# A change to a kernel

A Trainium2 kernel in raw Bass. Each change is traced through the code before it is run; then its result is given, and at the end why.

## The inputs

From the reference program:

~~~python
kernel_name = 'mk_audio_tower_d2_tok_audfeat512_r4_f5960c'
~~~

The reference program's inputs, by name, type and shape:

~~~text
x: float32 [16, 375, 128]
L0_tok_Wl: float32 [124, 128]
L0_tok_bl: float32 [124]
L0_tok_bias: float32 [128]
L0_tok_Wc: float32 [512, 128, 31]
L0_tok_bc: float32 [512]
L0_tok_W2: float32 [128, 512]
L0_tok_b2: float32 [128]
L0_attn_gamma: float32 [128]
L0_attn_beta: float32 [128]
L0_attn_w_qkv: float32 [1536, 128]
L0_attn_b_qkv: float32 [1536]
L0_attn_w_pos: float32 [512, 128]
L0_attn_w_out: float32 [128, 512]
L0_attn_b_out: float32 [128]
L0_attn_u_bias: float32 [8, 64]
L0_attn_v_bias: float32 [8, 64]
L0_ffn_gate_w: float32 [8, 128]
L0_ffn_w1: float32 [8, 256, 128]
L0_ffn_w2: float32 [8, 128, 256]
L0_ffn_sg_gate: float32 [256, 128]
L0_ffn_sg_up: float32 [256, 128]
L0_ffn_sg_down: float32 [128, 256]
L1_attn_w_in: float32 [384, 128]
L1_attn_b_in: float32 [384]
L1_attn_w_out: float32 [128, 128]
L1_attn_b_out: float32 [128]
L1_ffn_gate_w: float32 [64, 128]
L1_ffn_gate_b: float32 [64]
L1_ffn_w1: float32 [64, 128, 64]
L1_ffn_w3: float32 [64, 128, 64]
L1_ffn_w2: float32 [64, 64, 128]
~~~

## The kernel

This version passes the check below. Parts that the changes do not touch are left out, as marked.

~~~python
from contextlib import ExitStack
import numpy as np
import concourse.bass as bass
from concourse import mybir
F32 = mybir.dt.float32
F16 = mybir.dt.float16
BF16 = mybir.dt.bfloat16
U32 = mybir.dt.uint32
ALU = mybir.AluOpType
ACT = mybir.ActivationFunctionType
AX = mybir.AxisListType
B, T, C = 16, 375, 128
TAPS = 31
TOK = T - TAPS + 1
J = 3
A = TOK // J
# ... lines 17 to 20 left out
TW = TT + TAPS - 1
TP = TILES * TT
BROW = TW * HEADS_T
HID = 512
OC = HID // 128
H0, DH = 8, 64
E0, F0 = 8, 256
E1, F1, CAP = 64, 64, 256
# ... lines 29 to 34 stand in the diff
ALPHA = 1.6732632423543772848170429916717
LAMBDA = 1.0507009873554804934193349852946
EPS = 1e-5
UNITS = H0 * J
NE = 8
FILLS = 8
NHID = 2 * (E0 + 1)
PAIRS = H0 // 2
# ... lines 43 to 50 left out
PRODUCTS = [(0, (0, 1, 2, 3)), (2, (0, 2)), (1, (0, 1)), (4, (2, 3)), (3, (1, 3)),
            (5, (0,)), (6, (2,)), (7, (1,)), (8, (3,))]
GROUPS = [(0, 1), (2, 3), (4,), (5, 6), (7, 8)]
NPROD = len(PRODUCTS)
# ... lines 55 to 80 left out
def unit(u):
# ... lines 82 to 160 left out
    for r, use in enumerate(PROJ):
# ... lines 162 to 182 left out
    for use, t in uses:
# ... lines 184 to 189 left out
    for use, _ in uses:
# ... lines 191 to 193 left out
BANKS = 5
# ... lines 195 to 198 left out
C_USES = [("group", o, n) for o in range(OC) for n in range(len(GROUPS))] + [("w2", r) for r in range(2)]
# ... lines 200 to 221 left out
def pair_of(x):
    return x // 2 if isinstance(x, int) else Index(x.reg, x.off // 2, 1)
def parity(x):
    return (x if isinstance(x, int) else x.off) % 2
# ... lines 226 to 228 left out
        at = lambda n: back(b, -n) if have(n) else None
        self.b, self.parity = b, parity(b)
# ... lines 231 to 234 left out
        self.before = "first" if isinstance(b, int) and b == 1 else "full"
# ... lines 236 to 238 left out
def build(nc, dram, out, per):
    ctx = ExitStack()
    totals, named = {}, {}
    def sb(name, shape, dt=F32):
        return ctx.enter_context(nc.sbuf_tensor(name, shape, dt))
    class Signal:
        def __init__(self, name, each=1, by=1, primed=0):
            self.h, self.name, self.by, self.primed = ctx.enter_context(nc.semaphore(name)), name, by, primed
            self.each = each if each else per.get(name, 1)
            named[name] = self
        def at(self, b, k):
            return times(b, self.each * self.by) + (k + self.primed) * self.by
    with ctx:
        ident = sb("ident", [128, 128])
# ... lines 253 to 289 left out
        tokens = sb("tokens", [A, J])
# ... lines 291 to 375 left out
        gsum = sb("gsum", [A, J])
# ... lines 377 to 383 left out
        rows = [sb(f"rows{i}", [A, J, ROW]) for i in range(2)]
        sc = sb("sc", [A, J, E1])
# ... lines 386 to 391 left out
        mr = sb("mr", [A, J, E1])
        sel = sb("sel", [A, J, E1], BF16)
        carry = sb("carry", [A, E1])
        pos = sb("pos", [A, J, E1])
        slot_i = [sb(f"slot_i{i}", [A, J * 8], U32) for i in range(2)]
        W = [ctx.enter_context(nc.psum_tensor(f"W{i}", [128, 512], F32)) for i in range(BANKS)]
        L = ctx.enter_context(nc.psum_tensor("L", [128, 512], F32))
        Cb = [ctx.enter_context(nc.psum_tensor(f"Cb{i}", [128, 512], F32)) for i in range(2)]
        s_first = ctx.enter_context(nc.semaphore("logit_weights_loaded"))
        s_tokw = ctx.enter_context(nc.semaphore("tok_weights_loaded"))
        s_curw = ctx.enter_context(nc.semaphore("layer_weights_loaded"))
        s_stage = [ctx.enter_context(nc.semaphore(f"conv_stage_loaded{i}")) for i in range(3)]
        s_pad = ctx.enter_context(nc.semaphore("pads_zeroed"))
        s_zero = ctx.enter_context(nc.semaphore("band_zeroed"))
        s_held = ctx.enter_context(nc.semaphore("pool_held"))
        s_bandz = ctx.enter_context(nc.semaphore("band_dram_zeroed"))
        s_sum = ctx.enter_context(nc.semaphore("filter_sums_ready"))
        s_hi = ctx.enter_context(nc.semaphore("conv_hi_ready"))
        s_lo = ctx.enter_context(nc.semaphore("conv_lo_ready"))
        s_store = [ctx.enter_context(nc.semaphore(f"filters_stored{i}")) for i in range(SETUP_RING)]
        s_ident = ctx.enter_context(nc.semaphore("half_identity_ready"))
        s_set = ctx.enter_context(nc.semaphore("setup_dve_step"))
        s_pos = ctx.enter_context(nc.semaphore("setup_pos_ready"))
        s_posu = ctx.enter_context(nc.semaphore("setup_pos_used"))
        s_bias = ctx.enter_context(nc.semaphore("score_biases_ready"))
        s_off = ctx.enter_context(nc.semaphore("score_offsets_ready"))
        s_setup = ctx.enter_context(nc.semaphore("setup_done"))
        s_split = ctx.enter_context(nc.semaphore("split_weights_loaded"))
        s_whi = ctx.enter_context(nc.semaphore("layer_hi_ready"))
        s_vb = ctx.enter_context(nc.semaphore("value_bias_projected"))
        s_fill = ctx.enter_context(nc.semaphore("slots_emptied"))
# ... lines 423 to 438 left out
        xh_ready = [Signal("xh_ready"), Signal("late_xh_ready", 2), Signal("mix_xh_ready")]
# ... lines 440 to 462 left out
        y_added = Signal("y_added", E0 + 1)
# ... lines 464 to 472 left out
        step_main = Signal("dve_step_main", None)
        step_mix = Signal("dve_step_mix", None)
        step_late = Signal("dve_step_late", None)
        step_tok = Signal("dve_step_tok", None)
        rows_sent = [Signal(f"rows_sent{i}", J * 8, 16, primed=1 - i) for i in range(2)]
# ... lines 478 to 489 left out
        step_conv = Signal("dve_step_conv", None)
        step_seq = Signal("dve_step_phases", None)
# ... lines 492 to 502 left out
        def wait_freed(eng, ro, use):
# ... lines 504 to 516 left out
            sig = named[name]
            eng.wait_ge(sig.h, sig.at(back(ro.b, ago + behind), k))
# ... lines 519 to 531 left out
        filters_d = nc.dram_tensor("filters_dram", (CHUNKS, C, 2 * KT * 128), F16, kind="Internal").ap()
        band_skew = [bass.AP(tensor=band_d.tensor, offset=r * TILES * TT * BROW,
                             ap=[[BROW + HEADS_T, TT], [TT * BROW, TILES], [1, LK]]) for r in range(2)]
        band_rows = [band_d[r].rearrange("i t n -> t i n") for r in range(2)]
        first_loads = [(wlT, dram["wlT"]), (tok_bl, dram["tok_bl"].partition_broadcast(TT)),
                       (tok_mask, dram["tok_mask"])]
        tok_loads = [(ident, dram["ident"]), (tok_bias, dram["tok_bias"]), (conv_b, dram["conv_b"]),
                     (w2T, dram["w2T"]), (b2, dram["b2"].partition_broadcast(A))]
        layer_loads = [(beta, dram["beta"]),
                       (q_b, dram["q_b"]), (k_b, dram["k_b"]), (v_b, dram["v_b"]), (peT, dram["peT"]), (wposT, dram["wposT"]), (woT, dram["woT"]), (bo, dram["bo"].partition_broadcast(A)),
                       (gate0T, dram["gate0T"]), (w2eT, dram["w2eT"]),
                       (sdT, dram["sdT"]), (winT, dram["winT"]),
                       (bin_row, dram["bin_row"].partition_broadcast(A)),
                       (bo1, dram["bo1"].partition_broadcast(A)),
                       (gate1_b, dram["gate1_b"].partition_broadcast(A)), (tri_f, dram["tri"])]
        prime_loads = [(slot_base, dram["slot_base"]), (uv, dram["uv"]), (tokens, dram["tokens"]),
                       (gamma, dram["gamma"]), (kvmask, dram["kvmask"]), (wo1T, dram["wo1T"]),
                       (gate1T, dram["gate1T"]), (bin_col, dram["bin_col"])]
        def ap(x):
            return x if isinstance(x, bass.AP) else x.ap()
        areas = [area_k[:, :], qv[:, :], area_h[:, :]]
        used = [0] * 3
        def carve(area, n):
            used[area] += n
            assert used[area] <= areas[area].shape[1]
            return areas[area][:, used[area] - n:used[area]]
        e_rows = [carve(0, 2 * ROW).rearrange("p (c n) -> p c n", c=2) for _ in range(NE)]
        e_w13 = [carve(0, 2 * F1) for _ in range(NE)]
        e_w2 = [carve(0, C)[0:F1, :] for _ in range(NE)]
        e_y = [carve(1, 2 * C).rearrange("p (c n) -> p c n", c=2) for _ in range(NE)]
        e_idx = [carve(1, 2).bitcast(U32) for _ in range(NE)]
        e_xT = [carve(1, CAP) for _ in range(2)]
# ... lines 564 to 570 stand in the diff
        t_th = Signal("t_tanh", NE)
        t_s = Signal("t_step", None)
        t_h = Signal("t_h_ready", NE)
        t_yps = Signal("t_y_full", NE)
        t_y = Signal("t_y_ready", NE)
        t_out = [Signal(f"t_added{i}", 2, 16, primed=1) for i in range(NE)]
        t_sum = ctx.enter_context(nc.semaphore("sums_joined"))
        sum_rows = -(-(NTOK + CAP) // CAP) * CAP
        odd_d = nc.dram_tensor("odd_sum_dram", (sum_rows, C), F32, kind="Internal").ap()
        sums = [out, odd_d]
        up_bank = W[3:] + Cb
# ... lines 582 to 585 left out
        def filter_of(i, half):
            o, (_, phase) = i // NPROD, PRODUCTS[i % NPROD]
            if len(phase) == 4:
                return f_p
            if phase in ((0, 2), (1, 3)):
                return f_ab[:, :, phase[0] * 128:(phase[0] + 1) * 128]
            if len(phase) == 2:
                return f_cd[:, :, phase[0] * 64:phase[0] * 64 + 128]
            return phases[STAGE_OF[o]][:, :, phase[0], :]
# ... lines 595 to 597 left out
        def wait_filter(eng, i):
            o, phase = i // NPROD, PRODUCTS[i % NPROD][1]
            if len(phase) == 1:
                wait_raw(eng, o)
            else:
                eng.wait_ge(s_sum, 3 * o + (3 if phase in ((0, 1), (2, 3)) else 2))
# ... lines 604 to 608 left out
        def _(sp):
            def load_turned(tb):
                if not (isinstance(tb, int) and tb == 0):
                    sp.wait_ge(lg_full.h, lg_full.at(back(tb, 1), 1))
                src = bass.AP(tensor=xTp.tensor, offset=times(tb, C * TP), ap=[[TP, C], [1, TP]])
                sp.dma_start(x_T[:, :], src).then_inc(xT_loaded.h, 16)
            def load_windows(tb):
                if not (isinstance(tb, int) and tb == 0):
                    sp.wait_ge(tok_full.h, tok_full.at(back(tb, 1), len(TOK_USE)))
                src = bass.AP(tensor=xpad.tensor, offset=times(tb, (TP + 30) * C),
                              ap=[[C, TW], [TT * C, TILES], [1, C]])
                sp.dma_start(x_win[:, :, :], src).then_inc(xw_loaded.h, 16)
            def write_bands(tb):
                sp.wait_ge(taps_ready.h, taps_ready.at(tb, 1))
                sp.dma_start(band_skew[parity(tb)], lg[:, :, :]).then_inc(band_out.h, 16)
            def read_band(tb, t):
                if t == 0:
                    sp.wait_ge(band_out.h, band_out.at(tb, 1))
                if t >= 2:
                    sp.wait_ge(tok_full.h, tok_full.at(tb, 1 + TOK_USE.index(f"bT{t - 2}")))
                sp.dma_start(band[:, t % 2, :], band_rows[parity(tb)][:, t, :]).then_inc(band_in[t % 2].h, 16)
            load_turned(0)
            for dst, src in first_loads:
                sp.dma_start(ap(dst) if not isinstance(dst, bass.AP) else dst, src).then_inc(s_first, 16)
            sp.wait_ge(s_zero, 1)
            for rows_d in band_rows:
                for t in range(0, TILES, 2):
                    sp.dma_start(rows_d[:, t:t + 2, :], band[:, :, :]).then_inc(s_bandz, 16)
            load_windows(0)
            load_turned(1)
            for dst, src in tok_loads:
                sp.dma_start(ap(dst) if not isinstance(dst, bass.AP) else dst, src).then_inc(s_tokw, 16)
            load_turned(2)
            sp.wait_ge(s_bandz, 64)
# ... lines 643 to 664 left out
            every_batch(sp, iteration)
            def load_rows(pr, i):
                sp.dma_start(e_rows[i], slots_e[pr * NE + i]).then_inc(t_load[i].h, 16)
            def load_weights(pr, i):
                e = pr * NE + i
                sp.dma_start(e_w13[i][:, 0:F1], dram["w1e"][e]).then_inc(t_load[i].h, 16)
                sp.dma_start(e_w13[i][:, F1:], dram["w3e"][e]).then_inc(t_load[i].h, 16)
                sp.dma_start(e_w2[i], dram["w2e"][e]).then_inc(t_load[i].h, 16)
            slots_e = slots_d.rearrange("(e c p) n -> e p c n", c=2, p=128)
# ... lines 674 to 681 stand in the diff
                for i in range(NE):
                    sp.wait_ge(t_y.h, t_y.at(pr - 1, i + 1))
                    load_rows(pr, i)
                    load_weights(pr, i)
        @block.gpsimd
        def _(pool):
            pool.memset(minus_half[:, :], -0.5)
# ... lines 689 to 691 left out
            def load_raw(o):
                pool.dma_start(stage[STAGE_OF[o]][:, 0:TAPS * 128], dram["wc"][o]).then_inc(s_stage[STAGE_OF[o]], 16)
            pool.wait_ge(s_bandz, 64)
            load_raw(0)
            for sig, (dst, src) in zip(t_out, prime_loads):
                pool.dma_start(ap(dst), src).then_inc(sig.h, 16)
            pool.dma_start(out[NTOK:, :], dram["empty_slots"][:, 0:C]).then_inc(h3_stored.h, 16)
# ... lines 699 to 706 left out
            for name in "wqT", "wkT", "wvT", "w1T", "sgT", "suT":
                n = dram[name].shape[1]
                pool.dma_start(w_stage[:, at:at + n], dram[name]).then_inc(s_split, 16)
                at += n
            def empty_slots(n):
                first = n * (E1 // FILLS)
                ins = pool.dma_start(slots_d.rearrange("(e s) n -> e (s n)", e=E1)[first:first + E1 // FILLS, :],
                                     dram["empty_slots"].rearrange("s n -> (s n)").unsqueeze(0)
# ... lines 715 to 717 left out
                else:
                    ins.then_inc(rows_sent[0].h, 16)
# ... lines 720 to 733 left out
            def add_expert(f, e):
                pool.wait_ge(y_scaled.h, y_scaled.at(f, e + 1))
                pool.tensor_tensor(h1[:, :], h1[:, :], xh[2][:, :, :].rearrange("p j c -> p (j c)"), ALU.add)\
                    .then_inc(y_added.h, 1)
            def scatter(b, first, n):
                pool.wait_ge(rows_ready.h, rows_ready.at(b, 1))
                hold()
                for m in range(first, first + n):
                    pool.indirect_dma_start(
                        out=slots_d, out_offset=bass.IndirectOffsetOnAxis(ap=slot_i[parity(b)][:, m:m + 1], axis=0),
                        in_=rows[parity(b)][:, m // 8, :], in_offset=None, bounds_check=SLOTS - 1, oob_is_err=False)\
                        .then_inc(rows_sent[parity(b)].h, 16)
            SENDS = J * 8
            def iteration(ro):
# ... lines 748 to 759 left out
                if ro.send is not None:
                    store_rows(ro.send)
                    if isinstance(ro.send, int) and ro.send == 0:
                        pool.wait_ge(s_fill, 16 * (FILLS - 1))
                        pool.wait_ge(rows_sent[0].h, 16)
                        pool.wait_ge(h3_stored.h, 16)
                for e in range(E0):
# ... lines 767 to 770 left out
                    if ro.send is not None:
                        scatter(ro.send, e * SENDS // E0, SENDS // E0)
# ... lines 773 to 778 left out
                if ro.next is not None:
                    power(ro.next, 1, 0)
            power(0, 1, 0)
            every_batch(pool, iteration)
            store_rows(B - 2)
            scatter(B - 2, 0, 4)
            power(B - 1, 1, 1)
            scatter(B - 2, 4, 10)
# ... lines 787 to 793 stand in the diff
                pool.wait_ge(t_y.h, t_y.at(pr, i + 1))
                if i >= 2:
                    pool.wait_ge(t_out[i - 2].h, t_out[i - 2].at(pr, 2))
                else:
                    pool.wait_ge(t_out[i + NE - 2].h, t_out[i + NE - 2].at(pr, 0))
                hold()
                for c in range(2):
                    pool.indirect_dma_start(
                        out=sums[i % 2], out_offset=bass.IndirectOffsetOnAxis(ap=e_idx[i][:, c:c + 1], axis=0),
                        in_=e_y[i][:, c, :], in_offset=None, bounds_check=NTOK + CAP - 1, oob_is_err=True,
                        compute_op=ALU.add).then_inc(t_out[i].h, 16)
            with pool.Fori(0, E1 // NE) as pr:
                for i in range(NE):
                    add_rows(pr, i)
            for i in range(NE):
                pool.wait_ge(t_out[i].h, t_out[i].at(E1 // NE - 1, 2))
            wide = 2048
            flat = lambda x: x[0:NTOK, :].rearrange("t c -> (t c)").rearrange("(r n) -> r n", n=wide)
# ... lines 812 to 814 left out
        def _(pe):
            def mm(o, l, r, start=True, stop=True):
                return pe.matmul(o, l, r, start=start, stop=stop)
# ... lines 818 to 849 left out
            def conv(k, begin, end):
                first_pair = isinstance(k, int) and k == 0
                for n in range(begin, end):
# ... lines 853 to 857 left out
                    if n == 0 or WORK[n - 1][1] != i:
                        if GROUPS[g][0] == i:
                            at = C_USES.index(("group", o, g))
                            if at >= 2:
                                _, was, which = C_USES[at - 2]
# ... lines 863 to 899 left out
            def late(b, unit, tb):
# ... lines 901 to 903 left out
                if use == "ln3":
# ... lines 905 to 908 left out
                    else:
                        pe.wait_ge(y_ready.h, y_ready.at(B - 1, TILES))
                    pe.wait_ge(xh_ready[1].h, xh_ready[1].at(b, 1))
# ... lines 912 to 937 left out
                elif use == "ln4":
                    pe.wait_ge(xh_ready[1].h, xh_ready[1].at(b, 2))
# ... lines 940 to 952 left out
            def step(ro, use, what):
                bank, full, _ = bank_of(ro, use)
# ... lines 955 to 1035 left out
            def iteration(ro):
                if ro.a is not None:
                    pe.wait_ge(xh_ready[0].h, xh_ready[0].at(ro.a, 1))
                    step(ro, ("ln", 1), lambda w: turn(w, xh[0]))
                conv_at(ro, 0)
                if ro.f is not None:
                    pe.wait_ge(o_ready.h, o_ready.at(ro.f, PAIRS))
                    if ro.before == "first":
                        for sig, n, m in zip(w_full, W_PER, W_AT["first"][1]):
                            if n > m:
                                pe.sem_inc(sig.h, n - m)
# ... lines 1047 to 1051 left out
                for r, use in enumerate(PROJ):
# ... lines 1053 to 1055 left out
                    if ro.f is not None and r == ro.order.ln2:
                        pe.wait_ge(xh_ready[2].h, xh_ready[2].at(ro.f, 1))
# ... lines 1058 to 1098 left out
            def positions():
                pe.wait_ge(s_curw, 16 * len(layer_loads))
                pe.wait_ge(lg_taken.h, lg_taken.at(4, 1))
                for g in range(H0 // 2):
                    mm(W[g][:, 0:TOK], wposT[:, g * 128:(g + 1) * 128], peT).then_inc(s_pos, 1)
                for c in range(4):
                    last = mm(W[4][0:A, 0:C], v_b[:, c:c + 1].to_broadcast((128, A)), woT[:, c, :],
                              start=(c == 0), stop=(c == 3))
                last.then_inc(s_vb, 1)
            def score_offsets(first):
                pe.wait_ge(s_posu, PAIRS)
                for h in range(first, first + PAIRS):
# ... lines 1111 to 1113 left out
                    mm(W[h % PAIRS][0:A, 0:TOK], vmu[half, g:g + 1].to_broadcast((DH, A)), posb[g][half, :]).then_inc(s_pos, 1)
            for c in range(CHUNKS):
# ... lines 1116 to 1122 left out
                conv(0, FIRST_OF[c], FIRST_OF[c + 1])
            score_offsets(0)
            for r in range(2):
                tok_out(0, r)
            score_offsets(PAIRS)
            pe.wait_ge(s_setup, 1)
            pe.wait_ge(s_off, H0)
            pe.wait_ge(s_ident, 1)
            every_batch(pe, iteration)
            for n in range(LATE_PARTS):
# ... lines 1133 to 1141 stand in the diff
                if i >= 4:
                    pe.wait_ge(t_h.h, t_h.at(pr, i - 3))
                mm(up_bank[i % 4][0:F1, 0:CAP], e_w13[i][:, 0:F1], e_xT[i % 2])
                mm(up_bank[i % 4][0:F1, CAP:], e_w13[i][:, F1:], e_xT[i % 2]).then_inc(t_hps.h, 1)
            def expert_down(pr, i):
                pe.wait_ge(t_h.h, t_h.at(pr, i + 1))
                if i >= 2:
                    pe.wait_ge(t_y.h, t_y.at(pr, i - 1))
                for c in range(2):
                    last = mm(y_bank[i % 2][:, c * C:(c + 1) * C], e_h[i % 4][:, c * 128:(c + 1) * 128], e_w2[i])
                last.then_inc(t_yps.h, 1)
            def experts(pr, lag):
                for i in range(0, NE + lag, 2):
                    for k in i, i + 1:
                        if k < NE:
# ... lines 1157 to 1160 left out
                    for k in i, i + 1:
                        if k < NE:
                            expert_up(pr, k)
            experts(0, 2)
            with pe.Fori(1, E1 // NE) as pr:
                experts(pr, 4)
        @block.scalar
        def _(act):
# ... lines 1169 to 1171 left out
            def tok_band(tb, n):
                act.wait_ge(tok_full.h, tok_full.at(tb, 1 + n))
                t = n // 2
                if n == 0 and not (isinstance(tb, int) and tb < 2):
                    act.wait_ge(y_split.h, y_split.at(back(pair_of(tb), 1), 1))
# ... lines 1177 to 1233 left out
            def late(b, unit):
# ... lines 1235 to 1237 left out
                act.activation(sc[:, :, :], L[0:A, 0:J * E1], ACT.Exp, scale=-1.0).then_inc(gate1_exp.h, 1)
# ... lines 1239 to 1243 left out
            def scaled(ro, e):
# ... lines 1245 to 1247 left out
                else:
                    act.wait_ge(y_added.h, y_added.at(ro.f, e))
# ... lines 1250 to 1318 left out
            def copy_positions(g):
# ... lines 1320 to 1322 left out
                act.activation(posb[g], W[g][:, 0:TOK], ACT.Identity, bias=k_b[:, g:g + 1], scale=WS).then_inc(s_posu, 1)
            def copy_offsets(first):
# ... lines 1325 to 1327 left out
                for h in range(first, first + PAIRS):
                    act.wait_ge(s_pos, PAIRS + h + 1)
                    act.activation(offset_of[:, h, :], W[h % PAIRS][0:A, 0:TOK], ACT.Copy).then_inc(s_off, 1)
            tok_exp(0)
            act.wait_ge(s_tokw, 16 * len(tok_loads))
            act.activation(ident_h[:, :], ident[0:A, 0:A], ACT.Copy).then_inc(s_ident, 1)
# ... lines 1334 to 1349 left out
            for dst, src in layer_loads:
                act.dma_start(ap(dst) if not isinstance(dst, bass.AP) else dst, src).then_inc(s_curw, 16)
# ... lines 1352 to 1375 left out
            for n in range(LATE_PARTS):
                late(B - 1, n)
            def expert_xT(pr, i):
                act.wait_ge(t_xps.h, t_xps.at(pr, i + 1))
                act.activation(e_xT[i % 2], W[i % 2][:, 0:CAP], ACT.Copy).then_inc(t_xT.h, 1)
            def expert_tanh(pr, i):
                act.wait_ge(t_hps.h, t_hps.at(pr, i + 1))
                act.activation(e_th[i % 4], up_bank[i % 4][0:F1, 0:CAP], ACT.Tanh, scale=0.5).then_inc(t_th.h, 1)
            def experts(pr):
                for i in range(0, NE, 2):
# ... lines 1386 to 1390 left out
            with act.Fori(1, E1 // NE) as pr:
                experts(pr)
        @block.vector
        def _(dve):
            class Chain:
                def __init__(self, sig):
                    self.sig, self.b, self.n = sig, 0, 0
                def start(self, b):
                    self.b, self.n = b, 0
                def link(self, ins):
                    self.n += 1
# ... lines 1402 to 1409 stand in the diff
            def tok_softmax(nb, part):
                if part == 0:
                    tok.start(nb)
                    dve.wait_ge(lg_full.h, lg_full.at(nb, 1))
                    if not (isinstance(nb, int) and nb == 0):
                        dve.wait_ge(band_out.h, band_out.at(nb, 0))
                    dve.tensor_tensor(lg[:, :, :], logits_bank(nb)[0:TT, 0:TILES * LK].rearrange("p (i n) -> p i n", i=TILES),
                                      tok_mask[:, :, :], ALU.add).then_inc(lg_taken.h, 1)
                    dve.wait_ge(lg_taken.h, lg_taken.at(nb, 1))
                    tok.link(dve.tensor_reduce(flat(lmax), by_head, AX.X, ALU.max))
                elif part == 1:
                    dve.tensor_tensor(by_head, by_head, over_taps(lmax), ALU.subtract).then_inc(lg_sub.h, 1)
                elif part == 2:
                    dve.wait_ge(lg_exp.h, lg_exp.at(nb, 1))
                    tok.link(dve.tensor_reduce(flat(lsum), by_head, AX.X, ALU.add))
                    tok.link(dve.reciprocal(lsum[:, :], lsum[:, :]))
                else:
                    dve.tensor_tensor(by_head, by_head, over_taps(lsum), ALU.mult).then_inc(taps_ready.h, 1)
            def phases_of_y(k, part):
                now, later = y_phases[:, :, :, 0:ML], y_phases[:, :, :, 1:ML + 1]
                two = lambda x: x.to_broadcast((C, 2, 2, ML))
                if part == 0:
                    phase.start(k)
                    first = 2 * k if isinstance(k, int) else Index(k.reg, 2 * k.off, 2)
                    for r in range(2):
                        dve.wait_ge(y_ready.h, y_ready.at(back(first, -r), TILES))
                    dve.tensor_tensor(seq_of[1][1], now[:, 1:3], two(now[:, 3:4]), ALU.subtract)
                    dve.tensor_tensor(seq_of[2][1], later[:, 0:2], two(now[:, 3:4]), ALU.subtract)
                elif part == 1:
                    phase.link(dve.tensor_tensor(dif, y_phases[:, 0:3:2, :, 0:ML + 1],
                                                 y_phases[:, 1:2, :, 0:ML + 1].to_broadcast((C, 2, 2, ML + 1)), ALU.subtract))
# ... lines 1441 to 1510 left out
            def norm_rows(b, n, src, g):
# ... lines 1512 to 1516 left out
                ins.then_inc(xh_ready[g].h, 1)
            def split_x(dst, x, link, ready):
                link(dve.tensor_copy(dst[:, 0, :], x[:, :]))
                dve.tensor_tensor(dst[:, 1, :], x[:, :], dst[:, 0, :], ALU.subtract).then_inc(ready.h, 1)
# ... lines 1521 to 1531 left out
            def late(b, unit):
# ... lines 1533 to 1543 left out
                elif unit == 1:
                    norm_var(1, link)
                elif unit == 2:
# ... lines 1547 to 1551 left out
                elif use == "q1":
                    dve.tensor_tensor(qT1, L[:, 0:TOK].rearrange("c (j a) -> c j a", j=J),
                                      bin_col[:, :].unsqueeze(2).to_broadcast((C, J, A)), ALU.add)\
# ... lines 1555 to 1559 left out
                elif use == "kv":
                    dve.tensor_tensor(kv, L[:, 0:C], kvmask[:, :], ALU.mult).then_inc(kv_ready.h, 1)
                elif use == "g":
                    dve.tensor_copy(G, L[:, 0:C]).then_inc(g_ready.h, 1)
                    h2v = h2[:, :].rearrange("p (j c) -> p j c", j=J)
                    link(dve.tensor_tensor(h2v, h2v, bo1[:, :].unsqueeze(1).to_broadcast((A, J, C)), ALU.add))
                elif use == "out1":
                    dve.wait_ge(h3_stored.h, h3_stored.at(b, 0))
                    dve.tensor_tensor(h3[:, :], L[0:A, 0:J * C], h2[:, :], ALU.add).then_inc(h3_ready.h, 1)
                elif unit == 10:
                    dve.wait_ge(h3_ready.h, h3_ready.at(b, 1))
                    norm_sums(h3[:, :], 1, link)
                    norm_var(1, link)
                elif unit == 12:
                    if not (isinstance(b, int) and b < 2):
                        dve.wait_ge(rows_sent[parity(b)].h, rows_sent[parity(b)].at(pair_of(b), 0))
# ... lines 1576 to 1581 stand in the diff
                    link(dve.reciprocal(sc[:, :, :], sc[:, :, :]))
                    link(dve.tensor_tensor(ss3, sc[:, :, :], gate1_b[:, :].unsqueeze(1).to_broadcast((A, J, E1)), ALU.add))
                elif unit == 16:
                    dve.tensor_tensor(tlo[:, :, :], ss[:, :, 0:4], ss[:, :, 4:8], ALU.min)
                    link(dve.tensor_tensor(thi[:, :, :], ss[:, :, 0:4], ss[:, :, 4:8], ALU.max))
                    for w in (2, 1):
                        dve.tensor_tensor(tmi[:, :, 0:w], thi[:, :, 0:w], thi[:, :, w:2 * w], ALU.min)
                        link(dve.tensor_tensor(tlo[:, :, 0:w], tlo[:, :, 0:w], tlo[:, :, w:2 * w], ALU.max))
                        link(dve.tensor_tensor(thi[:, :, 0:w], thi[:, :, 0:w], thi[:, :, w:2 * w], ALU.max))
                        link(dve.tensor_tensor(tlo[:, :, 0:w], tlo[:, :, 0:w], tmi[:, :, 0:w], ALU.max))
                    link(dve.tensor_tensor(gl[:, :].unsqueeze(2), thi[:, :, 0:1], tlo[:, :, 0:1], ALU.add))
                elif unit == 17:
                    choose(gl[:, :], 4, link)
                elif unit == 18:
                    dve.tensor_scalar(gpen[:, :], chosen[:, :], 1.0, 1e30, ALU.subtract, ALU.mult)
                    link(dve.tensor_tensor(ss[:, :, :], ss[:, :, :], chosen[:, :].unsqueeze(2).to_broadcast((A, J * 8, 8)), ALU.mult))
                    link(dve.tensor_tensor(ss[:, :, :], ss[:, :, :], gpen[:, :].unsqueeze(2).to_broadcast((A, J * 8, 8)), ALU.add))
                elif unit == 19:
# ... lines 1600 to 1603 left out
                elif unit == 20:
                    hold()
                    for j in range(J):
                        ins = dve.match_replace(mr[:, j, :], top[:, j, :], ss3[:, j, :], -3e30)
                    link(ins)
                    dve.tensor_tensor(sel[:, :, :], mr[:, :, :], ss3, ALU.not_equal).then_inc(sel_ready.h, 1)
                    dve.wait_ge(sel_ready.h, sel_ready.at(b, 1))
                elif unit == 21:
# ... lines 1612 to 1631 stand in the diff
                    link(ins)
                    dve.tensor_scalar(slot_i[parity(b)][:, :], top[:, :, :].rearrange("p j k -> p (j k)"), -1.0,
                                                    float(SLOTS), ALU.mult, ALU.add).then_inc(rows_ready.h, 1)
            gl3 = gl[:, :].rearrange("p (j g) -> p j g", g=8)
            spread8 = lambda x: x[:, :].unsqueeze(2).to_broadcast((A, J, 8))
            def gate_logits(ro):
                bank = wait_full(dve, ro, ("gate0", 0))
                dve.tensor_copy(gl[:, :], bank[0:A, 0:J * E0]).then_inc(gate_taken.h, 1)
                dve.wait_ge(gate_taken.h, gate_taken.at(ro.f, 1))
                choose(gl[:, :], 2, mix.link)
                mix.link(dve.tensor_reduce(gmx[:, :], gl3, AX.X, ALU.max))
                dve.tensor_tensor(gl3, gl3, spread8(gmx), ALU.subtract).then_inc(gexp_in.h, 1)
            def gate_weights(ro):
                dve.wait_ge(gexp_out.h, gexp_out.at(ro.f, 1))
                mix.link(dve.tensor_tensor(comb[:, :], chosen[:, :], gl[:, :], ALU.mult))
                mix.link(dve.tensor_reduce(gsum[:, :], comb[:, :].rearrange("p (j g) -> p j g", g=8), AX.X, ALU.add))
                mix.link(dve.reciprocal(gsum[:, :], gsum[:, :]))
                c3 = comb[:, :].rearrange("p (j g) -> p j g", g=8)
                dve.scalar_tensor_tensor(c3, c3, 0.5 / WS, spread8(gsum), ALU.mult, ALU.mult).then_inc(comb_ready.h, 1)
                dve.wait_ge(comb_ready.h, comb_ready.at(ro.f, 1))
            def hidden(ro, n):
# ... lines 1653 to 1657 left out
                if e < E0:
                    bank = wait_full(dve, ro, ("hid", n))
                    dve.scalar_tensor_tensor(dst, th[:, n % 2, :], 1.0, bank[:, 0:TOK], ALU.add, ALU.mult)\
                        .then_inc(hid_ready.h, 1)
                else:
# ... lines 1663 to 1665 left out
                    dve.tensor_tensor(dst, bank[:, 0:TOK], sgate, ALU.mult).then_inc(hid_ready.h, 1)
# ... lines 1667 to 1673 left out
            def mixed(ro, e):
                bank = wait_full(dve, ro, ("Y", e))
                if ro.kind != "last":
                    dve.wait_ge(y_added.h, y_added.at(ro.f, E0))
# ... lines 1678 to 1682 left out
                ins.then_inc(y_added.h, 1)
                dve.wait_ge(y_added.h, y_added.at(ro.f, e + 1))
            def first_norm(b, part):
                own = h0[:, parity(b), :]
                if part == 0:
                    main.start(b)
                    dve.wait_ge(h0_ready.h, h0_ready.at(pair_of(b), parity(b) + 1))
# ... lines 1690 to 1693 left out
            def iteration(ro):
                own = h0[:, ro.parity, :]
# ... lines 1696 to 1718 left out
                for r, use in enumerate(PROJ):
# ... lines 1720 to 1724 left out
                    if ro.a is not None and r > 0 and name == "q":
                        bank = wait_full(dve, ro, ("q", n))
                        dve.wait_ge(q_hi_ready.h, q_hi_ready.at(ro.a, n + 1))
                        dve.scalar_tensor_tensor(Q[:, 1, n, :], bank[:, 0:TOK], q_b[:, n:n + 1], Q[:, 0, n, :],
                                                 ALU.add, ALU.subtract).then_inc(q_ready.h, 1)
                    name, n = PROJ[r - 2] or (None, 0)
                    if ro.a is not None and r > 1 and name == "k":
                        dve.wait_ge(k_hi_ready.h, k_hi_ready.at(ro.a, n + 1))
                        dve.tensor_tensor(K[:, 1, n, :], th[:, n % 2, :], K[:, 0, n, :], ALU.subtract).then_inc(k_ready.h, 1)
# ... lines 1734 to 1746 left out
                for s in range(STEPS):
# ... lines 1748 to 1750 left out
                    if ro.a is not None and g is not None:
# ... lines 1752 to 1755 left out
                        dve.scalar_tensor_tensor(prec_hl[:, 1, pair, :], prec[:, pair, :], CS, prec_hl[:, 0, pair, :],
                                                 ALU.mult, ALU.subtract).then_inc(prec_ready.h, 1)
# ... lines 1758 to 1776 left out
                    if ro.a is not None and g is not None:
                        dve.wait_ge(sums_spread.h, sums_spread.at(ro.a, g + 1))
                        bank = wait_full(dve, ro, ("O", g))
                        dve.tensor_tensor(OT[:, g, :], bank[:, 0:TOK], sums_b[:, :], ALU.mult).then_inc(o_ready.h, 1)
# ... lines 1781 to 1791 left out
            def split_filter(i):
                dve.wait_ge(s_hi, i + 1)
                hi, lo = (setup_tile(i)[:, x, :].rearrange("p (k n) -> p k n", k=KT) for x in range(2))
                dve.scalar_tensor_tensor(lo, filter_of(i, 1), CS, hi, ALU.mult, ALU.subtract).then_inc(s_lo, 1)
            def weights_low():
                dve.wait_ge(s_whi, 1)
                dve.scalar_tensor_tensor(w_hl[:, 1, :], w_stage, WS, w_hl[:, 0, :], ALU.mult, ALU.subtract).then_inc(s_setup, 1)
            def biases():
                dve.wait_ge(s_curw, 16 * len(layer_loads))
                for sig in t_out:
                    dve.wait_ge(sig.h, 16)
# ... lines 1803 to 1806 left out
                dve.tensor_scalar(k_b[:, :], k_b[:, :], WS, None, ALU.mult).then_inc(s_bias, 1)
# ... lines 1808 to 1865 left out
            every_batch(dve, iteration)
            for n in range(LATE_PARTS):
                late(B - 1, n)
            expert = Chain(t_s)
            def expert_h(pr, i):
                k = i % 4
                dve.wait_ge(t_th.h, t_th.at(pr, i + 1))
# ... lines 1873 to 1893 stand in the diff
            experts(0, 2)
            with dve.Fori(1, E1 // NE) as pr:
                experts(pr, 4)
    return totals
def pack(i):
    f = lambda a: np.ascontiguousarray(a)
    d = {}
    x = i["x"]
    pad = (TAPS - 1) // 2
    x = np.concatenate([x, np.zeros((1, T, C), np.float32)], axis=0)
    zrow = np.zeros((B + 1, pad, C), np.float32)
    xpad = np.concatenate([zrow, x, np.zeros((B + 1, TP - T, C), np.float32), zrow], axis=1)
# ... lines 1906 to 1910 left out
    t = np.arange(TP)[:, None] + np.arange(TAPS)[None, :] - pad
    ok = (t >= 0) & (t < T)
    mask = np.where(ok, 0.0, -1e30).astype(np.float32).reshape(TILES, TT, TAPS)
    d["tok_mask"] = f(np.repeat(mask.transpose(1, 0, 2)[..., None], HEADS_T, axis=3).reshape(TT, TILES, LK))
# ... lines 1915 to 1920 left out
    wq, wk, wv = np.split(i["L0_attn_w_qkv"], 3, axis=0)
    bq, bk, bv = np.split(i["L0_attn_b_qkv"], 3)
# ... lines 1923 to 1928 left out
    d["uv"] = f(np.concatenate([by_pair(i["L0_attn_u_bias"]), by_pair(i["L0_attn_v_bias"])], axis=1))
    rel = np.arange(TOK, dtype=np.float32)[:, None] - np.arange(C, dtype=np.float32)[None, :]
    freq = np.exp(-np.arange(0, 2 * C, 2, dtype=np.float32) * np.float32(np.log(10000.0) / C)).astype(np.float32)
    angle = (rel * freq[None, :]).astype(np.float32)
    pe = np.where(np.arange(C)[None, :] % 2 == 0, np.cos(angle), np.sin(angle)).astype(np.float32)
# ... lines 1934 to 1938 left out
    d["w1T"] = f(i["L0_ffn_w1"].reshape(E0 * F0, C).T)
    d["w2eT"] = f(i["L0_ffn_w2"].transpose(0, 2, 1).reshape(E0 * 2, 128, C).transpose(1, 0, 2))
    d["sgT"], d["suT"] = f(i["L0_ffn_sg_gate"].T), f(i["L0_ffn_sg_up"].T)
    d["sdT"] = f(i["L0_ffn_sg_down"].T.reshape(2, 128, C).transpose(1, 0, 2))
    d["winT"] = f(i["L1_attn_w_in"].T)
    d["bin_col"] = f(i["L1_attn_b_in"].reshape(3, C).T)
    d["bin_row"] = f(i["L1_attn_b_in"])
    d["kvmask"] = np.kron(np.eye(8, dtype=np.float32), np.full((16, 16), 0.25, np.float32))
    d["wo1T"] = f(i["L1_attn_w_out"].T)
    d["bo1"] = f(i["L1_attn_b_out"])
    d["gate1T"] = f(i["L1_ffn_gate_w"].T)
# ... lines 1950 to 1963 stand in the diff
    import concourse.bacc as bacc
    from concourse.bass_utils import run_bass_kernel_spmd
    arrays = {f"in_{k}": v for k, v in pack({k: np.asarray(v) for k, v in inputs.items()}).items()}
    def program(per):
        nc = bacc.Bacc("TRN2", target_bir_lowering=False, num_devices=1)
        dram = {k[3:]: nc.dram_tensor(k, v.shape, F32, kind="ExternalInput").ap() for k, v in arrays.items()}
        out = nc.dram_tensor("out", (NTOK + CAP, C), F32, kind="ExternalOutput").ap()
        return nc, build(nc, dram, out, per)
    _, per = program({})
# ... lines 1973 to 1975 left out
    return result.results[0]["out"][:NTOK].reshape(B, TOK, C)
~~~

## The check

Each version is built for the chip and then run in the instruction-level simulator with its race detector on. The run must end, and the outputs must be finite and agree with the reference within bounds. A version can fail by a data race, a semaphore race, a deadlock, NaN or inf, wrong values, a read of memory that it has not written, or a refusal by the build. The simulator fills memory that was never written with NaN and refuses most reads of bytes that still belong to an earlier tile.

## Change 1, to the kernel above

~~~diff
--- before.py
+++ after.py
@@ -29,6 +29,7 @@
 NTOK = B * TOK
 ROW = C + E1 + 1
 SLOTS = E1 * CAP
+MARK = NTOK + CAP
 CS = 2048.0
 WS = 16.0
 SCORE = 64 ** -0.5 / WS ** 2
@@ -564,7 +565,24 @@
         e_th = [carve(1, CAP)[0:F1, :] for _ in range(4)]
         e_s = carve(1, CAP)[0:F1, :]
         e_h = [carve(2, CAP)[0:F1, :] for _ in range(4)]
+        e_w = [carve(2, 2) for _ in range(NE)]
+        e_mark = [carve(2, 2) for _ in range(NE)]
+        halves = lambda n: carve(2, n // 2)[0:A, :].bitcast(F16)
+        slot_no = carve(2, CAP)[0:A, :]
+        slot_no_h = halves(CAP)
+        hot = [halves(J * CAP).rearrange("p (j n) -> p j n", j=J) for _ in range(4)]
+        x_last = halves(2 * J * C).rearrange("p (x j c) -> p x j c", x=2, j=J)
+        w_last = halves(2 * J * (E1 + NE)).rearrange("p (j x e) -> p j x e", j=J, x=2)
+        place_last = carve(2, J * (E1 + NE))[0:A, :].rearrange("p (j e) -> p j e", j=J)
+        few_w = halves(J * (2 * NE + 2)).rearrange("p (j n) -> p j n", j=J)[:, :, 0:2 * NE + 1]
+        few_at = carve(2, J * NE)[0:A, :].rearrange("p (j e) -> p j e", j=J)
+        FEW = 2 * NE + 1
         t_load = [Signal(f"t_loaded{i}", 4, 16) for i in range(NE)]
+        t_slots = ctx.enter_context(nc.semaphore("slot_numbers_loaded"))
+        t_few = Signal("t_few_ready", 1)
+        t_last = Signal("t_last_batch_step", None)
+        t_hot = Signal("t_hot_ready", NE)
+        t_sel = Signal("t_row_tails_taken", NE)
         t_xps = Signal("t_x_turned", NE)
         t_xT = Signal("t_xT_ready", NE)
         t_hps = Signal("t_h_full", NE)
@@ -674,8 +692,11 @@
             sp.wait_ge(o_ready.h, o_ready.at(B - 1, PAIRS))
             for i in range(NE):
                 load_weights(0, i)
-            for sig in rows_sent:
-                sp.wait_ge(sig.h, sig.at(B // 2 - 1, J * 8))
+            sp.wait_ge(y_added.h, y_added.at(B - 1, E0 + 1))
+            sp.dma_start(slot_no, dram["slot_numbers"].partition_broadcast(A)).then_inc(t_slots, 16)
+            for b in B - 3, B - 2:
+                sig = rows_sent[parity(b)]
+                sp.wait_ge(sig.h, sig.at(pair_of(b), J * 8))
             for i in range(NE):
                 load_rows(0, i)
             with sp.Fori(1, E1 // NE) as pr:
@@ -787,7 +808,6 @@
             power(B - 1, 2, 1)
             scatter(B - 2, 14, SENDS - 14)
             store_rows(B - 1)
-            scatter(B - 1, 0, SENDS)
             pool.wait_ge(h3_stored.h, h3_stored.at(B - 1, 1))
             pool.wait_ge(t_sum, 16)
             def add_rows(pr, i):
@@ -1133,9 +1153,22 @@
                 late(B - 1, n, None)
             turn_bank, y_bank = W[0:2], [W[2], L]
             def expert_in(pr, i):
+                bank = turn_bank[i % 2]
                 pe.wait_ge(t_load[i].h, t_load[i].at(pr, 4))
+                if i >= 2 or not isinstance(pr, int):
+                    pe.wait_ge(t_sel.h, t_sel.at(pr, i - 1))
+                pe.wait_ge(t_hot.h, t_hot.at(pr, i + 1))
                 for c in range(2):
-                    last = pe.transpose(turn_bank[i % 2][:, c * 128:(c + 1) * 128], e_rows[i][:, c, 0:C], ident[:, :])
+                    tail = bank[:, CAP + c * FEW:CAP + (c + 1) * FEW]
+                    for j in range(J):
+                        mm(tail, hot[i % 4][:, j, c * 128:(c + 1) * 128], few_w[:, j, :], start=(j == 0), stop=(j == J - 1))
+                for c in range(2):
+                    x = bank[:, c * 128:(c + 1) * 128]
+                    mm(x, e_rows[i][:, c, 0:C], ident[:, :], start=True, stop=False)
+                    for j in range(J):
+                        for n in range(2):
+                            last = mm(x, x_last[:, n, j, :], hot[i % 4][:, j, c * 128:(c + 1) * 128],
+                                      start=False, stop=(j == J - 1 and n == 1))
                 last.then_inc(t_xps.h, 1)
             def expert_up(pr, i):
                 pe.wait_ge(t_xT.h, t_xT.at(pr, i + 1))
@@ -1402,8 +1435,8 @@
                     totals[self.sig.name] = max(totals.get(self.sig.name, 0), self.n)
                     ins.then_inc(self.sig.h, 1)
                     dve.wait_ge(self.sig.h, self.sig.at(self.b, self.n))
-            main, mix, late_chain, tok, conv, phase = [
-                Chain(s) for s in (step_main, step_mix, step_late, step_tok, step_conv, step_seq)]
+            main, mix, late_chain, tok, conv, phase, last_chain = [
+                Chain(s) for s in (step_main, step_mix, step_late, step_tok, step_conv, step_seq, t_last)]
             by_head = lg[:, :, :].rearrange("p i (k h) -> p i h k", h=HEADS_T)
             flat = lambda x: x[:, :].rearrange("p (i h) -> p i h", h=HEADS_T)
             over_taps = lambda x: flat(x).unsqueeze(3).to_broadcast((TT, TILES, HEADS_T, TAPS))
@@ -1576,6 +1609,16 @@
                     norm_rows(b, 2, h3[:, :], 1)
                 elif use == "ln4":
                     dve.tensor_copy(xTs[1][:, :], L[:, 0:TOK]).then_inc(xT_ready[1].h, 1)
+                    if b == B - 1:
+                        own = rows[parity(b)][:, :, 0:C]
+                        dve.wait_ge(xh_ready[1].h, xh_ready[1].at(b, 2))
+                        last_chain.start(0)
+                        last_chain.link(dve.tensor_copy(x_last[:, 0], own))
+                        dve.tensor_tensor(x_last[:, 1], own, x_last[:, 0], ALU.subtract)
+                        dve.memset(place_last[:, :, E1:], 0.0)
+                        last_chain.link(dve.memset(w_last[:, :, :, E1:], 0.0))
+                        dve.wait_ge(t_slots, 16)
+                        last_chain.link(dve.tensor_copy(slot_no_h, slot_no))
                 elif unit == 15:
                     dve.wait_ge(gate1_exp.h, gate1_exp.at(b, 1))
                     link(dve.tensor_scalar(sc[:, :, :], sc[:, :, :], 1.0, None, ALU.add))
@@ -1612,20 +1655,30 @@
                     link(dve.tensor_tensor(sc[:, :, :], sc[:, :, :], sel[:, :, :], ALU.mult))
                     link(dve.tensor_reduce(gsum[:, :], sc[:, :, :], AX.X, ALU.add))
                     link(dve.reciprocal(gsum[:, :], gsum[:, :]))
-                    dve.scalar_tensor_tensor(rows[parity(b)][:, :, C:C + E1], sc[:, :, :], 2.5,
-                                             gsum[:, :].unsqueeze(2).to_broadcast((A, J, E1)), ALU.mult, ALU.mult)
-                    link(dve.tensor_copy(rows[parity(b)][:, :, C + E1], tokens[:, :]))
-                    link(dve.tensor_scalar(tokens[:, :], tokens[:, :], float(TOK), None, ALU.add))
+                    own = rows[parity(b)][:, :, C:C + E1]
+                    ins = dve.scalar_tensor_tensor(own, sc[:, :, :], 2.5,
+                                                   gsum[:, :].unsqueeze(2).to_broadcast((A, J, E1)), ALU.mult, ALU.mult)
+                    if b == B - 1:
+                        last_chain.link(ins)
+                        last_chain.link(dve.tensor_copy(w_last[:, :, 0, 0:E1], own))
+                        last_chain.link(dve.tensor_tensor(w_last[:, :, 1, 0:E1], own, w_last[:, :, 0, 0:E1], ALU.subtract))
+                        dve.tensor_copy(few_w[:, :, 2 * NE], tokens[:, :])
+                    else:
+                        link(dve.tensor_copy(rows[parity(b)][:, :, C + E1], tokens[:, :]))
+                        link(dve.tensor_scalar(tokens[:, :], tokens[:, :], -float(TOK), None, ALU.add))
                 elif use == "count":
                     link(dve.tensor_tensor(pos[:, :, :], L[0:A, 0:J * E1].rearrange("p (j e) -> p j e", j=J),
                                            carry[:, :].unsqueeze(1).to_broadcast((A, J, E1)), ALU.add))
                     dve.tensor_tensor(carry[:, :], L[0:A, J * E1:(J + 1) * E1], carry[:, :], ALU.add)\
                         .then_inc(counted.h, 1)
                     link(dve.scalar_tensor_tensor(mr[:, :, :], pos[:, :, :], float(CAP), sel[:, :, :], ALU.is_lt, ALU.mult))
+                    if b == B - 1:
+                        last_chain.link(dve.scalar_tensor_tensor(place_last[:, :, 0:E1], pos[:, :, :], 1.0, mr[:, :, :], ALU.add, ALU.mult))
+                        return
                     link(dve.tensor_tensor(pos[:, :, :], slot_base[:, :].unsqueeze(1).to_broadcast((A, J, E1)), pos[:, :, :],
                                            ALU.subtract))
                     link(dve.tensor_tensor(pos[:, :, :], pos[:, :, :], mr[:, :, :], ALU.mult))
-                elif unit == 23:
+                elif unit == 23 and b != B - 1:
                     hold()
                     for j in range(J):
                         ins = dve.max(top[:, j, :], pos[:, j, :])
@@ -1873,21 +1926,52 @@
                 expert.link(dve.scalar_tensor_tensor(e_s, e_th[k], 1.0, up_bank[k][0:F1, 0:CAP], ALU.add, ALU.mult))
                 dve.tensor_tensor(e_h[k], up_bank[k][0:F1, CAP:], e_s, ALU.mult).then_inc(t_h.h, 1)
                 dve.wait_ge(t_h.h, t_h.at(pr, i + 1))
+            def expert_few(pr):
+                ids = bass.ds(pr * NE, NE)
+                dve.tensor_copy(few_w[:, :, 0:2 * NE].rearrange("p j (x e) -> p j x e", x=2), w_last[:, :, :, ids])
+                dve.tensor_copy(few_at, place_last[:, :, ids]).then_inc(t_few.h, 1)
+                dve.wait_ge(t_few.h, t_few.at(pr, 1))
+            def expert_hot(pr, i):
+                if i >= 4 or not isinstance(pr, int):
+                    dve.wait_ge(t_xps.h, t_xps.at(pr, i - 3))
+                for j in range(J):
+                    n = i % NE
+                    ins = dve.tensor_scalar(hot[i % 4][:, j, :], slot_no_h, few_at[:, j, n:n + 1], None, ALU.is_equal)
+                ins.then_inc(t_hot.h, 1)
+            def expert_tail(pr, i):
+                dve.wait_ge(t_xT.h, t_xT.at(pr, i + 1))
+                tails = (W[0], W[1])[i % 2][:, CAP:CAP + 2 * FEW].rearrange("p (c n) -> p c n", c=2)
+                expert.link(dve.tensor_reduce(e_w[i], tails[:, :, i:2 * NE:NE], AX.X, ALU.add))
+                w = e_rows[i][:, :, bass.ds(pr * NE + (C + i), 1)]
+                dve.tensor_tensor(e_w[i].unsqueeze(2), e_w[i].unsqueeze(2), w, ALU.add)
+                dve.tensor_tensor(e_mark[i], tails[:, :, 2 * NE], e_rows[i][:, :, C + E1], ALU.max).then_inc(t_sel.h, 1)
             def expert_y(pr, i):
+                dve.wait_ge(t_sel.h, t_sel.at(pr, i + 1))
                 dve.wait_ge(t_out[i].h, t_out[i].at(pr, 0))
                 dve.wait_ge(t_yps.h, t_yps.at(pr, i + 1))
-                dve.tensor_copy(e_idx[i], e_rows[i][:, :, C + E1])
+                dve.tensor_scalar(e_idx[i], e_mark[i], -1.0, float(MARK), ALU.mult, ALU.add)
                 y = (W[2], L)[i % 2]
                 for c in range(2):
-                    w = e_rows[i][:, c, bass.ds(pr * NE + (C + i), 1)]
-                    ins = dve.tensor_scalar(e_y[i][:, c, :], y[:, c * C:(c + 1) * C], w, 0.5, ALU.mult, ALU.mult)
+                    ins = dve.tensor_scalar(e_y[i][:, c, :], y[:, c * C:(c + 1) * C], e_w[i][:, c:c + 1], 0.5, ALU.mult, ALU.mult)
                 ins.then_inc(t_y.h, 1)
             def experts(pr, lag):
                 expert.start(pr)
+                if isinstance(pr, int):
+                    expert_few(pr)
+                    for k in range(2):
+                        expert_hot(pr, k)
                 for i in range(0, NE + lag, 2):
+                    if i == NE:
+                        expert_few(pr + 1)
+                    for k in (i, i + 1) if i == NE else (i + 2, i + 3):
+                        if k < NE or i == NE:
+                            expert_hot(pr, k)
                     for k in i - lag, i - lag + 1:
                         if k >= 0:
                             expert_y(pr, k)
+                    for k in i, i + 1:
+                        if k < NE:
+                            expert_tail(pr, k)
                     for k in i, i + 1:
                         if k < NE:
                             expert_h(pr, k)
@@ -1950,14 +2034,15 @@
     d["gate1_b"] = f(i["L1_ffn_gate_b"])
     d["w1e"], d["w3e"], d["w2e"] = f(i["L1_ffn_w1"]), f(i["L1_ffn_w3"]), f(i["L1_ffn_w2"])
     d["slot_base"] = np.broadcast_to(SLOTS - CAP * np.arange(E1, dtype=np.float32), (A, E1)).copy()
-    d["tokens"] = (np.arange(A)[:, None] * J + np.arange(J)[None, :]).astype(np.float32)
+    d["tokens"] = (MARK - np.arange(A)[:, None] * J - np.arange(J)[None, :]).astype(np.float32)
     a = np.arange(A)
     tri = np.stack([a[:, None] < a[None, :], a[:, None] <= a[None, :], np.ones((A, A), bool)], axis=1)
     d["tri"] = tri.astype(np.float32)
     d["ident"] = np.eye(128, dtype=np.float32)
     empty = np.zeros((CAP, ROW), np.float32)
-    empty[:, C + E1] = NTOK + np.arange(CAP)
+    empty[:, C + E1] = MARK - NTOK - np.arange(CAP)
     d["empty_slots"] = empty
+    d["slot_numbers"] = np.arange(1, CAP + 1, dtype=np.float32)
     d["zero_rows"] = np.zeros(-(-(NTOK + CAP) // CAP) * CAP // 128 * C, np.float32)
     return d
 def kernel(**inputs):
~~~

### Trace

1. Hunks in order.
 - Constants: `MARK = NTOK + CAP`.
 - Area 2 (`area_h`): new carves `e_w`, `e_mark`, `slot_no`, `slot_no_h`, `hot`, `x_last`, `w_last`, `place_last`, `few_w`, `few_at`; five new semaphores.
 - SP: loads `slot_no` after `y_added`; row loads wait for batches 13 and 14 only.
 - Pool: the scatter of batch 15 is removed.
 - PE `expert_in`: one-hot matmuls into `W[0]`/`W[1]`, columns 0..255 for x and 256..289 for tails; new waits `t_sel`, `t_hot`.
 - DVE `Chain`: `last_chain`. DVE `late`: batch 15 fills `x_last`, `w_last`, `place_last` and the token column.
 - DVE experts: `expert_few`, `expert_hot`, `expert_tail`, changed `expert_y`.
 - Pack: `tokens` and the empty marks count down from `MARK`; `slot_numbers` is 1..256.

2. Token arithmetic. NTOK = 16·345 = 5520 and MARK = 5776. After 15 steps of `-float(TOK)`, batch 15 holds 5776−5175 = 601 down to 257. fp16 is exact there. Empty marks are 256−k, so 256 down to 1. `ALU.max` picks the last batch's 257..601 over an empty slot's at most 256, and for a slot filled earlier the tail is 0. `e_idx = MARK - mark` gives 5175..5519 for batch 15 and 5520..5775 for empty slots, within `bounds_check=NTOK + CAP - 1`. Indices stay unique within one 128-row DMA. Closed.

3. Placement. `place_last = (pos + 1) * mr`, with `mr` being `pos < CAP` times `sel`: 0 when unselected or overflowing, else 1..256. `slot_no_h` holds 1..256 exactly in fp16. Slot p of expert e sits at row e·256 + c·128 + partition, matching columns `c * 128` of `hot`. The dropped scatter index, SLOTS − (SLOTS − 256e − pos), is the same slot. Closed.

4. Matmul shapes. Tail: lhsT `hot` [115,128], rhs `few_w[:, j, :]` [115,17], output [128,17] in columns 256..272 and 273..289. x: `e_rows` [128,128] against `ident` gives the transpose, then lhsT `x_last` [115,128] with `hot` [115,128] adds [128,128]. Each matmul has a dtype pair that agrees (F32/F32 or F16/F16).
 Does a second `start=True` in the bank destroy an earlier sum? By the Trainium skill's PSUM page it clears bits, not data. Tail 0, tail 1, x 0 and x 1 are complete groups issued one after another, and MATMULs complete in program order, so none is open when another starts. Closed.

5. Bank reuse. `expert_in(i)` waits `t_sel.at(pr, i - 1)`, which is the tail of expert i−2 in the same bank: i=2 waits 1; pr=1, i=0 waits 7 (expert 6); i=1 waits 8. The tail first waits `t_xT.at(pr, i + 1)`, so ACT has finished with the bank before DVE reads it, and PE writes after DVE. No collision. For i=0,1 of pr=0 the bank's earlier readers are covered by `t_hot`, which DVE raises after its `late(B - 1)`. Closed.

6. `hot` ring of 4. pr=0: hots 0,1 come before the loop; trip i=0 makes 2,3; trip 2 makes 4 (waits xps 1) and 5; trip 4 makes 6,7; trip 8 makes 8,9 (waits xps 5 and 6), which are the next pr's 0,1. So `t_hot` counts 10 when pr=1 begins, and pr=1 needs `at(1, 1)` = 9. In pr=1, trip 0 makes k=2, waiting `at(1, -1)` = 7: slot 2's last reader was expert 6, the 7th. The last pr makes two unused hots from `ids` 64..71, inside the 72-wide buffers, whose tails were zeroed by the two memsets. Closed.

7. Is `few_w` overwritten while PE still reads it? `expert_few(pr + 1)` runs at trip i=8, after trip 6's `expert_tail(7)` waited `t_xT.at(pr, 8)`. ACT raised that after `t_xps` 8, which follows the last tail matmul. `few_at` is read and written by DVE alone, and the write is followed by a `t_few` wait before its use as a scalar. Closed.

8. Deadlock walk. DVE: hot0–3, then tail0 needs xT1. PE: in0 needs hot 1 and the loads; SP's loads need `rows_sent` of 13 and 14, which Pool sends without any batch-15 signal. PE in2 needs sel 1 and hot 3, both done in DVE's trip 0. DVE trip 2: hot4 needs xps 1; y0 needs yps 1, which needs h 1 from trip 0. PE lines 1157 to 1160 are left out, so their exact order is taken only from the calls printed around them. Middle trip of pr≥1, i=4: hot6 waits xps 3, already raised; y0 follows. At pr=1, loads need `t_y` 0..8, raised in pr=0's trips 2..8. No cycle appears.

9. Removed scatter. `rows_ready` of batch 15 no longer rises; its printed waiter was `scatter(B - 1...)`, also gone. `rows_sent[1]` ends at batch 13: `pair_of(13)` = 6, so SP waits its final total; batch 14 waits `at(7, 24)` on `rows_sent[0]`. Late unit 12 for batch 15 waits `at(7, 0)` on parity 1, the same total. `return` in "count" skips only work for slot numbers. Closed.

10. Former ordering via batch 15's `rows_sent`: PE, ACT and DVE expert work now hangs on `t_hot`, issued after DVE's late part, so `W`, `L`, `e_xT` and `e_h` keep that guard. SP's `load_rows` into area 0 begins earlier, after `o_ready` and `y_added` of batch 15; weights already went into that same area after `o_ready`. Whether a late buffer shares area 0 or area 2 is in left-out lines; no printed name shows it.

11. New DVE reads. `x_last` reads `rows` after `xh_ready[1].at(b, 2)`; the hi copy is linked before the subtraction. `slot_no` is read after `t_slots`. SP reaches that DMA after `y_added(B-1)`, before the late part needs it. `w_last` hi is linked before lo. `e_w` after the reduce is linked; `expert_y` waits `t_sel`, placed after the in-place add on DVE. `tails[:, :, i:2 * NE:NE]` selects columns i and i+8, the hi and lo weights; for i=7 that is 7 and 15. Output F32. The mark instruction has one PSUM input and one SBUF input, all from partition 0. Closed.

12. Chain totals: DVE's `expert` now links 8 tails plus 8 h per pr, 16 in both the pr=0 call and the loop, so `t_step` is uniform. `last_chain` starts at 0 and runs once.

13. Space in area 2: 1024 + 32 + 256 + 128 + 1536 + 384 + 216 + 216 + 27 + 24 = 3843 words. The width of `area_h` is left out, so the total cannot be judged; `carve` asserts it.

14. Weighing: no fault follows from the printed lines. The riskiest new access is the DVE tail read of `W[i % 2]` beside PE and ACT, closed by `dve.wait_ge(t_xT.h, t_xT.at(pr, i + 1))` and PE's `t_sel` wait. Residual risk is the unseen area size and overlays. The forecast is a pass.

Verdict before the run: it passes the check (chance of passing: 77 in 100).

### Result

The version passed the check. It also gave the right result on a Trainium2 chip.

## Why change 1 passed

A near version failed with a data race:

~~~text
PsumBankConflict: PSUM bank conflict (core 0): Activation READ(W0) and the earlier DVE READ(W0) both use PSUM bank 0, partitions 0-31, and nothing orders them: the earlier instruction is DVE instruction #4148 and engine Activation is only synchronized with DVE instructions through #4144.
Prior Instruction I-33512 : DVE TensorReduce wait:S[t_x_turned]>=1 out=[dt.float32@area_h_set+1024:[[4830, 128], [1, 2]]] in=[dt.float32@W0_set+256:[[512, 128], [17, 2], [8, 2]]] op=AluOpType.add axis=AxisListType.X  update:S[t_step]++1
[cut]
~~~

From that version to this one:

~~~diff
--- before.py
+++ after.py
@@ -1940,5 +1940,5 @@
                 ins.then_inc(t_hot.h, 1)
             def expert_tail(pr, i):
-                dve.wait_ge(t_xps.h, t_xps.at(pr, i + 1))
+                dve.wait_ge(t_xT.h, t_xT.at(pr, i + 1))
                 tails = (W[0], W[1])[i % 2][:, CAP:CAP + 2 * FEW].rearrange("p (c n) -> p c n", c=2)
                 expert.link(dve.tensor_reduce(e_w[i], tails[:, :, i:2 * NE:NE], AX.X, ALU.add))
@@ -1962,15 +1962,15 @@
                         expert_hot(pr, k)
                 for i in range(0, NE + lag, 2):
-                    for k in i, i + 1:
-                        if k < NE:
-                            expert_tail(pr, k)
-                    for k in i + 2, i + 3:
-                        if k == NE:
-                            expert_few(pr + 1)
-                        if k < NE + 2:
+                    if i == NE:
+                        expert_few(pr + 1)
+                    for k in (i, i + 1) if i == NE else (i + 2, i + 3):
+                        if k < NE or i == NE:
                             expert_hot(pr, k)
                     for k in i - lag, i - lag + 1:
                         if k >= 0:
                             expert_y(pr, k)
+                    for k in i, i + 1:
+                        if k < NE:
+                            expert_tail(pr, k)
                     for k in i, i + 1:
                         if k < NE:
~~~

The likeliest break was PSUM banks `W[0]` and `W[1]`. One bank now holds x in columns 0..255, which ACT copies in `expert_xT`, and the tails in columns 256..289, which DVE reduces. Both become ready on the same `t_xps`.

The deciding rule is the Trainium skill's PSUM page: two engines on one bank and quadrant at once collide, reads against reads and disjoint columns included. The message applies the same rule.

In the near version `expert_tail` waited `t_xps`. DVE #4148, a TensorReduce with `wait:S[t_x_turned]>=1` over `[17, 2], [8, 2]` at W0+256, is `expert_tail`'s reduce for expert 0. ACT's READ(W0) is likely `expert_xT`, which waits for the same count, so nothing ordered the two.

Here `dve.wait_ge(t_xT.h, t_xT.at(pr, i + 1))` starts the tail only after ACT's copy has incremented `t_xT`. In the other direction, ACT's next copy from that bank waits for `t_xps`. PE raises it only after `expert_in` waited `t_sel.at(pr, i - 1)`, which DVE raises on its last tail read. So PE, ACT and DVE take each bank in turn. The second hunk only reorders DVE's issue: under the printed waits the old order would also have been safe with `t_xT` (not run).

The trace in hindsight. The forecast was right. Step 5 decided it: "The tail first waits `t_xT.at(pr, i + 1)`", with PE's `t_sel` wait closing the return path; step 14 ranked that access first.

Step 8 is false in "loads need `t_y` 0..8": SP waits `t_y.at(pr - 1, i + 1)`, so pr=1 needs 1..8. Its "without any batch-15 signal" is not shown either: before the last scatters of batch 14 Pool runs `power(B - 1, 1, 1)` and `power(B - 1, 2, 1)`, whose bodies and waits are left out. The step's conclusion stands.

Step 8 also leaned on PE lines left out, and step 10 on unprinted overlays; the pass settles both for this version in the simulator, and the chip run gave the right result. Step 13's 3843 words recount correctly, and the near message's row stride of 4830 for `area_h` shows that they fit.

To carry over. When a change lets a second engine read other columns of a PSUM bank and quadrant that one engine already reads, check that one reader is ordered after the other's completion, not only after the shared producer, and that the producer's next write there is ordered after the last reader.
